# A change to a kernel

A Trainium2 kernel in raw Bass. Each change is traced through the code before it is run; then its result is given, and at the end why.

## The inputs

From the reference program:

~~~python
kernel_name = 'mk_lm_tower_d1_tok_ids1024_r4_4e2a29'
~~~

The reference program's inputs, by name, type and shape:

~~~text
x: int32 [4, 512]
L0_tok_weight: float32 [256, 50257]
L0_tok_bias: float32 [256]
L0_attn_x_r: float32 [1, 1, 256]
L0_attn_x_w: float32 [1, 1, 256]
L0_attn_x_k: float32 [1, 1, 256]
L0_attn_x_v: float32 [1, 1, 256]
L0_attn_x_a: float32 [1, 1, 256]
L0_attn_x_g: float32 [1, 1, 256]
L0_attn_w0: float32 [1, 1, 256]
L0_attn_w1: float32 [256, 64]
L0_attn_w2: float32 [64, 256]
L0_attn_a0: float32 [1, 1, 256]
L0_attn_a1: float32 [256, 64]
L0_attn_a2: float32 [64, 256]
L0_attn_v0: float32 [1, 1, 256]
L0_attn_v1: float32 [256, 32]
L0_attn_v2: float32 [32, 256]
L0_attn_g1: float32 [256, 128]
L0_attn_g2: float32 [128, 256]
L0_attn_k_k: float32 [1, 1, 256]
L0_attn_k_a: float32 [1, 1, 256]
L0_attn_r_k: float32 [4, 64]
L0_attn_Wr: float32 [256, 256]
L0_attn_Wk: float32 [256, 256]
L0_attn_Wv: float32 [256, 256]
L0_attn_Wo: float32 [256, 256]
L0_attn_ln_w: float32 [256]
L0_attn_ln_b: float32 [256]
L0_ffn_w_red: float32 [256, 16]
L0_ffn_wg: float32 [8, 16]
L0_ffn_W1: float32 [8, 256, 512]
L0_ffn_b1: float32 [8, 512]
L0_ffn_W2: float32 [8, 512, 256]
L0_ffn_b2: float32 [8, 256]
~~~

## The kernel

This version passes the check below. Parts that the changes do not touch are left out, as marked.

~~~python
import functools
from contextlib import ExitStack
import concourse.bass as bass
from concourse import mybir
F32 = mybir.dt.float32
U32 = mybir.dt.uint32
ALU = mybir.AluOpType
ACT = mybir.ActivationFunctionType
AX = mybir.AxisListType
B, T, C = 4, 512, 256
H, HS = 4, 64
L = 32
TILES = T // L
CH = 2
SLABS = TILES // CH
BLK = CH * B
NT = BLK * L
UN = CH * H
GR = 2 * H
SL = CH * L
E, HID, G = 8, 512, 16
HC = HID // 128
FT = 4
FN = FT * 128
WB, XB = 3, 6
ROUTE = """esum score scan_t more start tiles end base passed start2 place place2 place3 place_int slot_int slot base_no of_tile owner owner2 spare""".split()
SORTED = TILES + E - 1
DECAY = -0.6065306597126334
LIFT, LN2 = 20, 0.6931471805599453
LN_EPS, GN_EPS, KEY_LEAST = 1e-5, 0.00064, 1e-24
ORDER = """Q.X0:0 F.xn:2 P.norm:1 O.red:-1 R.T0:0 Q.T0:0 P.v:1 R.L0:0 Q.X1:0 P.lv:1 R.T1:0 Q.T1:0 P.lwa:1 R.L1:0 F.xT:2 O.yn:-1 N.st:-2
Q.X2:0 P.vga:1 R.T2:0 F.xx:2 Q.T2:0 R.L2:0 P.key:1 P.wup:1 Q.W0:0 O.zT:-1 P.lg:1 N.rs:-2 Q.X3:0 R.T3:0 P.cum:1 P.vc:1 N.lm:-2 P.decay:1 N.xn:-2
R.T6:-1 Q.T3:0 P.rt:1 R.L3:0 Q.A0:0 P.kP:1 P.ar:1 P.tokk:1 P.bP:1 Q.S0:0 R.T4:0 P.k:2 P.M:1 F.stats:3 F.rstd:3 P.q:1 O.out:-1 R.L6:-1 R.L4:0
Q.W1:0 P.g:1 O.add:-1 R.T5:0 Q.A1:0 P.tokb:1 P.masks:1 Q.S1:0 R.L5:0 O.sq:0 P.r:2 R.T7:-2 R.L7:-2 E.norm:0 E.turn:0 E.fold:0""".split()
EARLY = 2
MIXES = ["x_k", "x_r", "x_v", "x_w", "x_a", "x_g"]
HEADED = ["k_k", "k_a", "a0"]
CONSTS = [("ident", 128), ("ones_bd", 128), ("tri", B * SL), ("within", 2 * L), ("pairs", L), ("eye", L), ("low", 4 * L), ("iota", E),
          ("before", 128), ("tile_rows", TILES), ("tile_no", SORTED), ("slots", 128), ("row_no", TILES), ("spare_no", SORTED), ("mixes", 2 * len(MIXES)), ("headed", 2 * len(HEADED)), ("r_k_of", H),
          ("ln_rows", 2 * C)]
def routed(step):
    return ROUTE.index(step) + 1
def turns():
    steps = [(step[:step.index(":")], int(step[step.index(":") + 1:])) for step in ORDER]
    least, most = min(ahead for _, ahead in steps), max(ahead for _, ahead in steps)
    for turn in range(-most, SLABS - least):
        for step, ahead in steps:
            if 0 <= turn + ahead < SLABS:
                yield step, turn + ahead
def build(nc, table, tokens, tok_bias, consts, W, w1, w2, a1, a2, v1, v2, g1, g2, w_red, wg, W1, W2, b2, kept, out):
    ctx = ExitStack()
    with ctx:
        def sem(name):
            return ctx.enter_context(nc.semaphore(name))
        at = [0]
        WORDS = 52000
        arena = ctx.enter_context(nc.sbuf_tensor("arena", [128, WORDS], F32))
        def carve(*dims):
            n = 1
            for d in dims:
                n *= d
            flat = arena[:, at[0]:at[0] + n]
            at[0] += n
            assert at[0] <= WORDS, at[0]
            if len(dims) == 1:
                return flat
            names = "abcdef"[:len(dims)]
            return flat.rearrange(f"p ({' '.join(names)}) -> p {' '.join(names)}",
                                  **{k: d for k, d in zip(names[:-1], dims[:-1])})
        res = xn2 = carve(TILES, C)
        cst = {}
        consts_at = at[0]
        for name, width in CONSTS:
            cst[name] = carve(width)
        all_consts = arena[:, consts_at:at[0]]
        mixed_by = {name: cst["mixes"][:, 2 * k:2 * k + 2] for k, name in enumerate(MIXES)}
        head_of = {name: cst["headed"][:, 2 * k:2 * k + 2] for k, name in enumerate(HEADED)}
        less_k_a, less_mean, vmean, less_least, lifted_least = carve(2), carve(CH), carve(UN), carve(1), carve(1)
        ln_w, ln_b = cst["ln_rows"][:, 0:C], cst["ln_rows"][:, C:2 * C]
        stats = carve(CH, 6)
        stats2 = carve(TILES, 6)
        moments, moments2 = carve(CH, 2), carve(TILES, 2)
        stdev, rstd = carve(CH), carve(CH)
        stdev2, rstd2, less_mean2 = carve(TILES), carve(TILES), carve(TILES)
        eps_ln, eps_gn, lift = carve(1), carve(1), carve(1)
        ids = carve(TILES).bitcast(U32)
        zero_row = carve(C)
        ident = cst["ident"]
        shared = at[0]
        bias_rows = carve(C)
        w_sb = {k: carve(2, C) for k in "rkvo"}
        w1_sb, a1_sb, v1_sb, g1_sb = carve(2, 64), carve(2, 64), carve(2, 32), carve(2, 128)
        w2_sb, a2_sb, v2_sb, g2_sb = carve(C), carve(C), carve(C), carve(C)
        xn = carve(CH, C)
        xT = carve(2, CH + 1, B * L)
        xx = carve(2, NT).rearrange("p a (b t) -> p a b t", b=BLK)
        mix = [carve(2, NT) for _ in range(3)]
        low_v, low_w, low_a, low_g = carve(NT), carve(NT), carve(NT), carve(NT)
        r, k, kk, ksq, iclr, inv, t1, bn, rk = (carve(GR * SL) for _ in range(9))
        invp, kP, bP = (carve(GR * SL) for _ in range(3))
        prod = [carve(2, B, SL + 1) for _ in range(2)]
        ar = [carve(2, CH, B, 2 * L) for _ in range(2)]
        state = carve(B, 2, HS)
        v, v2nd, vgate, sig_w, gate, rtv = (carve(CH, C) for _ in range(6))
        vsum, rt = carve(UN), carve(UN)
        vc, gw, qg = ([carve(CH, C) for _ in range(2)] for _ in range(3))
        n_b, m_k = ([carve(UN, 2 * L) for _ in range(2)] for _ in range(2))
        k_tok, b_tok = ([carve(UN, HS) for _ in range(2)] for _ in range(2))
        tu = [carve(2, UN, L) for _ in range(2)]
        y_t = carve(UN, L)
        w_s, sa = carve(C), carve(C)
        ysq, yn, z = carve(CH, C), carve(CH, C), carve(CH, C)
        yvar, yrs = carve(UN), carve(UN)
        zT = carve(2, NT)
        attn_end = at[0]
        xT2 = [carve(2, CH * 128) for _ in range(2)]
        xn2_last = carve(CH, C)
        W2_sb = carve(E * HC * C)
        b2_sb = carve(E * C)
        wred_sb, wl = carve(2 * 128), carve(2, E)
        wg_sb, wgn, wgsq, wgT, wgs = carve(G), carve(G), carve(G), carve(E), carve(3)
# ... lines 122 to 142 left out
        ps = ctx.enter_context(nc.psum_tensor("ps", [128, 8, 512], F32))
# ... lines 144 to 147 left out
        rtvb_ok m_ps nb_ok t0_ok u_ok x_ps x_ok t_ps t_ok w_ps w_ok sa_ps sa_ok s_ps y_ps s_ok0 s_sum s_ok1 ysq_ok yvar_ok
        lny_ok yrs_ok yn_ok yg_ok z_ok zT_ps zT_ok o_ps slab_ok zero_ok ffn_in b2_in w2_in stats2_ok mom2_ok sd2_ok rstd2_ok
        lessm2_ok xn2_ok wg_v wg_a wgT_ps wgT_ok wl_ps wl_ok xT2_ps xT2_ok lg2_ps
        logits_ok topv_ok topi_ok topf_ok onehot_ok dif_ok exp_ok ffn_set trash_in res_kept xn2_kept tot_ps wanted_ok slot_ok lists_ps
        lists_ok owner_u w1_in0 w1_in1 w1_in2 xs_in0 xs_in1 xs_in2 xs_in3 xs_in4 xs_in5 xsT_ps xsT_ok h_ps pre_ok act_ok o2_ps ob_ok o2_ok
        o_out0 o_out1""".split()
        s = {n: sem(n) for n in names}
        block = ctx.enter_context(nc.Block())
        def after(engine, name, n, most=None):
            if n > 0:
                engine.wait_ge(s[name], n if most is None else min(n, most))
        def quarter(b):
            return slice(L * b, L * b + L)
        def half(e):
            return slice(HS * e, HS * e + HS)
        def by_group(x):
            return x.rearrange("p (g c t) -> p g c t", g=GR, c=CH)
        def pair(x, h2):
            return x[:, h2 * NT:(h2 + 1) * NT]
        def chunk(x, h2, c):
            return x[:, h2 * NT + c * 128:h2 * NT + (c + 1) * 128]
        def flat(x):
            return x.rearrange("p a b -> p (a b)")
        def per_unit(x):
            return x.rearrange("p c (h i) -> p (c h) i", h=H)
        @block.sync
        def _(sp):
            sp.dma_start(bias_rows, tok_bias[:, :]).then_inc(s["bias_in"], 16)
            sp.dma_start(all_consts, consts[:, :]).then_inc(s["consts_in"], 16)
            sp.dma_start(w_sb["k"], W[1]).then_inc(s["wk_in"], 16)
            sp.dma_start(w_sb["r"], W[0]).then_inc(s["wr_in"], 16)
            sp.dma_start(w_sb["v"], W[2]).then_inc(s["weights_in"], 16)
            for dst, src in ((v1_sb, v1), (w1_sb, w1), (a1_sb, a1), (g1_sb, g1)):
                sp.dma_start(dst, src[:, :, :]).then_inc(s["weights_in"], 16)
            for dst, src, rows in ((w2_sb, w2, 65), (a2_sb, a2, 128), (v2_sb, v2, 33), (g2_sb, g2, 128)):
                sp.dma_start(dst[0:rows, :], src[:, :]).then_inc(s["weights_in"], 16)
            sp.dma_start(w_sb["o"], W[3]).then_inc(s["weights_in"], 16)
            sp.wait_ge(s["zero_ok"], 1)
            sp.dma_start(kept[0:1, :].rearrange("r (w x) -> r w x", w=2), zero_row[0:1, :].unsqueeze(1).broadcast_to([1, 2, C])).then_inc(s["trash_in"], 16)
            sp.dma_start(wred_sb[0:G, :], w_red[:, :]).then_inc(s["ffn_in"], 16)
            sp.dma_start(wg_sb[0:E, :], wg[:, :]).then_inc(s["ffn_in"], 16)
            def keep(i):
                of = kept[1 + i * CH * 128:1 + (i + 1) * CH * 128, :].rearrange("(c p) (w x) -> p c w x", p=128, w=2)
                sp.wait_ge(s["slab_ok"], i + 1)
                sp.dma_start(of[:, :, 1, :], res[:, i * CH:(i + 1) * CH, :]).then_inc(s["res_kept"], 16)
                sp.wait_ge(s["xn2_ok"], i + 1)
                sp.dma_start(of[:, :, 0, :], xn2[:, i * CH:(i + 1) * CH, :] if i < SLABS - 1 else xn2_last).then_inc(s["xn2_kept"], 16)
            keep(0)
            for e in range(E):
                sp.dma_start(W2_sb[:, e * HC * C:(e + 1) * HC * C], W2[e]).then_inc(s["w2_in"], 16)
            sp.dma_start(b2_sb, b2[:, :]).then_inc(s["b2_in"], 16)
            for i in range(1, SLABS):
                keep(i)
            def load_w(q):
                if q >= WB:
                    sp.wait_ge(s["pre_ok"], q - WB + 1)
                e = sp.value_load(owner[0:1, q:q + 1], min_val=0, max_val=E - 1)
                sp.dma_start(W1_s[q % WB], W1[bass.ds(e, 1)].rearrange("e p x -> (e p) x")).then_inc(s[f"w1_in{q % WB}"], 16)
            sp.wait_ge(s["owner_u"], 1)
            for q in range(SORTED):
                load_w(q)
            for b in range(2):
                sp.wait_ge(s[f"o_out{b}"], 16 * ((SORTED + 1 - b) // 2))
        @block.gpsimd
        def _(pool):
            P = nc.gpsimd
            pool.dma_start(ids, tokens[:, :]).then_inc(s["ids_in"], 16)
            pool.wait_ge(s["ids_in"], 16)
            for t in range(TILES):
                pool.indirect_dma_start(out=res[:, t, :], out_offset=None, in_=table[:, :],
                                        in_offset=bass.IndirectOffsetOnAxis(ap=ids[:, t:t + 1], axis=0)
                                        ).then_inc(s[f"rows_in{t // CH}" if t < 2 * CH else "rows_in"], 16)
            pool.wait_ge(s["consts_in"], 16)
            pool.wait_ge(s["bias_in"], 16)
            def emit(step, i):
                n, par = i + 1, i % 2
                if step == "F.stats":
                    pool.wait_ge(s["biased"], n)
                    rows = res[:, i * CH:(i + 1) * CH, :]
                    P.tensor_tensor(rows, rows, bias_rows.unsqueeze(1).broadcast_to([128, CH, C]), ALU.add).then_inc(s["res_ok"], 1)
                elif step == "P.lv":
                    pool.wait_ge(s["v_ok"], n)
                    P.tensor_tensor(v2nd, v, v, ALU.subtract).then_inc(s["vd_ok"], 1)
                elif step == "P.vga":
                    pool.wait_ge(s["vg_ok"], n)
                    pool.wait_ge(s["vd_ok"], n)
                    P.tensor_tensor(v2nd, v2nd, vgate, ALU.mult).then_inc(s["vs_ok"], 1)
                    pool.wait_ge(s["vs_ok"], n)
                    P.tensor_tensor(v2nd, v2nd, v, ALU.add).then_inc(s["v2_ok"], 1)
                elif step == "P.g":
                    P.tensor_tensor(gw[par], gate, ln_w.unsqueeze(1).broadcast_to([128, CH, C]), ALU.mult)
                elif step == "P.vc":
                    pool.wait_ge(s["vmean_ok"], n)
                    P.tensor_tensor(per_unit(vc[par]), per_unit(v2nd), vmean.unsqueeze(2).broadcast_to([128, UN, HS]), ALU.subtract).then_inc(s["vc_ok"], 1)
                elif step == "P.q":
                    pool.wait_ge(s["rt_ok"], n)
                    P.tensor_tensor(per_unit(rtv), per_unit(v2nd), rt.unsqueeze(2).broadcast_to([128, UN, HS]), ALU.mult).then_inc(s["rtv_ok"], 1)
                    pool.wait_ge(s["rtv_ok"], n)
                    P.tensor_tensor(rtv, rtv, ln_b.unsqueeze(1).broadcast_to([128, CH, C]), ALU.add).then_inc(s["rtvb_ok"], 1)
                    pool.wait_ge(s["rtvb_ok"], n)
                    pool.wait_ge(s["g_ok"], n)
                    P.tensor_tensor(qg[par], rtv, gate, ALU.mult)
                elif step == "O.yn":
                    pool.wait_ge(s["yn_ok"], n)
                    P.tensor_tensor(yn, yn, gw[par], ALU.mult).then_inc(s["yg_ok"], 1)
                    pool.wait_ge(s["yg_ok"], n)
                    P.tensor_tensor(z, yn, qg[par], ALU.add).then_inc(s["z_ok"], 1)
            for step, i in turns():
                emit(step, i)
            def fetch(q):
                pool.indirect_dma_start(out=x_s[q % XB].rearrange("p w x -> p (w x)"), out_offset=None, in_=kept[:, :],
                                        in_offset=bass.IndirectOffsetOnAxis(ap=rows_u[:, q:q + 1], axis=0)
                                        ).then_inc(s[f"xs_in{q % XB}"], 16)
            pool.wait_ge(s["trash_in"], 16)
            pool.wait_ge(s["xn2_kept"], 16 * SLABS)
            pool.wait_ge(s["res_kept"], 16 * SLABS)
            pool.wait_ge(s["lists_ok"], 1)
            for q in range(XB):
# ... lines 266 to 274 left out
        def _(act):
            A = nc.scalar
# ... lines 277 to 279 left out
            def emit(step, i):
                n, par = i + 1, i % 2
                if step == "F.rstd":
                    act.wait_ge(s["mom1_ok"], n)
                    A.activation(stdev[:, 0:CH], moments[:, 0:CH, 1], ACT.Ln, bias=eps_ln).then_inc(s["sd1_ok"], 1)
                    act.wait_ge(s["sd1_ok"], n)
                    A.activation(rstd[:, 0:CH], stdev[:, 0:CH], ACT.Exp, scale=-0.5).then_inc(s["rstd1_ok"], 1)
                elif step == "F.xn":
                    act.wait_ge(s["lessm_ok"], n)
                    for c in range(CH):
                        last = A.activation(xn[:, c, :], xn[:, c, :], ACT.Identity, scale=rstd[:, c:c + 1], bias=less_mean[:, c:c + 1])
                    last.then_inc(s["xn_ok"], 1)
                elif step == "F.xT":
                    after(act, "mix_ok", 6 * i)
                    A.copy(xT[:, :, 0, :], xT[:, :, CH, :]).then_inc(s["xT_carry"], 1)
                    act.wait_ge(s["xT_carry"], n)
                    act.wait_ge(s["xT_ps"], n)
                    A.copy(xT[:, :, 1:CH + 1, :], ps[:, 0, :].rearrange("p (a c t) -> p a c t", a=2, c=CH)).then_inc(s["xT_ok"], 1)
                elif step == "P.k":
                    act.wait_ge(s["k_ps"], n)
# ... lines 300 to 309 left out
                elif step == "P.v":
                    A.preload_act_table_set("sigmoid_and_others")
                    act.wait_ge(s["v_ps"], n)
                    A.copy(flat(v), ps[:, 3, :]).then_inc(s["v_ok"], 1)
                elif step == "P.lv":
                    act.wait_ge(s["lv_ps"], n)
                    A.copy(low_v[0:32, :], ps[0:32, 0, 0:NT]).then_inc(s["lv_ok"], 1)
                elif step == "P.lwa":
                    act.wait_ge(s["lwa_ps"], n)
                    A.activation(low_w[0:64, :], ps[0:64, 1, 0:NT], ACT.Tanh)
                    A.copy(low_a[64:128, :], ps[64:128, 1, 0:NT]).then_inc(s["la_ok"], 1)
                elif step == "P.vga":
                    act.wait_ge(s["vga_ps"], n)
                    for h2 in range(2):
# ... lines 324 to 329 left out
                    A.activation(flat(vgate), ps[:, 2, :], ACT.Sigmoid).then_inc(s["vg_ok"], 1)
                elif step == "P.wup":
                    act.wait_ge(s["wup_ps"], n)
                    A.activation(flat(sig_w), ps[:, 3, :], ACT.Sigmoid).then_inc(s["sig_ok"], 1)
                elif step == "P.lg":
                    act.wait_ge(s["lg_ps"], n)
                    A.activation(low_g, ps[:, 0, 0:NT], ACT.Sigmoid)
                    A.preload_act_table_set("natural_log_exp_and_others")
                elif step == "P.g":
                    act.wait_ge(s["g_ps"], n)
                    A.copy(flat(gate), ps[:, 0, :]).then_inc(s["g_ok"], 1)
                elif step == "P.decay":
                    act.wait_ge(s["cum_ps"], n)
                    for h2 in range(2):
# ... lines 344 to 354 left out
                elif step == "P.rt":
                    act.wait_ge(s["rt_ps"], n)
                    after(act, "rtv_ok", i)
                    A.copy(rt, ps[:, 1, 0:UN]).then_inc(s["rt_ok"], 1)
                elif step == "P.tokk":
                    act.wait_ge(s["tokk_ps"], n)
# ... lines 361 to 413 left out
                elif step == "O.zT":
                    act.wait_ge(s["zT_ps"], n)
                    A.copy(flat(zT), ps[:, 7, :]).then_inc(s["zT_ok"], 1)
            for step, i in turns():
                emit(step, i)
# ... lines 419 to 421 left out
            def copy_x(q):
                b = q % 2
                act.wait_ge(s["xsT_ps"], q + 1)
                if q >= 2:
                    act.wait_ge(s["h_ps"], q - 1)
                nc.scalar.copy(x_sT[b], ps[:, b, 0:256].rearrange("p (a t) -> p a t", a=2)).then_inc(s["xsT_ok"], 1)
            def gelu_h(q):
                act.wait_ge(s["pre_ok"], q + 1)
                nc.scalar.activation(hT[q % 2], h_pre[q % 2], ACT.Gelu).then_inc(s["act_ok"], 1)
# ... lines 431 to 439 left out
        def _(dve):
            V = nc.vector
# ... lines 442 to 459 left out
            dve.wait_ge(s["consts_in"], 16)
            V.tensor_scalar(less_k_a, head_of["k_a"], -1.0, 1.0, ALU.mult, ALU.add).then_inc(s["zeroed"], 1)
            dve.wait_ge(s["bias_in"], 16)
            state_by = state.rearrange("p (b e) h i -> p e b (h i)", e=2)
            ps_state = ps[:, 6:8, 0:C].rearrange("p e (b x) -> p e b x", b=2)
            def mixed(j):
                for p in range(2):
                    last = V.scalar_tensor_tensor(out=mix[j % 3][:, p, :], in0=xx[:, p].rearrange("p b t -> p (b t)"),
                                                  scalar=mixed_by[MIXES[j]][:, p:p + 1],
                                                  in1=xT[:, p, 1:CH + 1, :].rearrange("p c t -> p (c t)"),
                                                  op0=ALU.mult, op1=ALU.add)
                return last
            def emit(step, i):
                n, par = i + 1, i % 2
                t_m, u_m = tu[par][:, 0], tu[par][:, 1]
                if step == "F.stats":
                    dve.wait_ge(*((s["rows_in"], 16 * (TILES - 2 * CH)) if i > 1 else (s[f"rows_in{i}"], 16 * CH)))
                    V.tensor_tensor(xn, res[:, i * CH:(i + 1) * CH, :], bias_rows.unsqueeze(1).broadcast_to([128, CH, C]), ALU.add).then_inc(s["biased"], 1)
                    dve.wait_ge(s["biased"], n)
                    for c in range(CH):
# ... lines 480 to 485 left out
                elif step == "F.xn":
                    dve.wait_ge(s["rstd1_ok"], n)
                    V.scalar_tensor_tensor(out=less_mean, in0=moments[:, 0:CH, 0], scalar=-1.0, in1=rstd[:, 0:CH], op0=ALU.mult, op1=ALU.mult).then_inc(s["lessm_ok"], 1)
                elif step == "F.xx":
                    dve.wait_ge(s["xT_ok"], n)
                    xb = xT.rearrange("p a c (b t) -> p a (c b) t", t=L)
                    V.tensor_tensor(xx[:, :, :, 1:L], xb[:, :, B:B + BLK, 0:L - 1], xb[:, :, B:B + BLK, 1:L], ALU.subtract)
                    V.tensor_tensor(xx[:, :, :, 0:1], xb[:, :, 0:BLK, L - 1:L], xb[:, :, B:B + BLK, 0:1], ALU.subtract).then_inc(s["xx_ok"], 1)
                    dve.wait_ge(s["xx_ok"], n)
                    mixed(0).then_inc(s["mix_ok"], 1)
# ... lines 496 to 522 left out
                elif step == "P.kP":
                    dve.wait_ge(s["invp_ok"], n)
                    V.tensor_tensor(kP, k, invp, ALU.mult).then_inc(s["kP_ok"], 1)
                elif step == "P.bP":
                    V.tensor_tensor(bP, bn, invp, ALU.mult).then_inc(s["bP_ok"], 1)
                elif step == "P.vc":
                    dve.wait_ge(s["v2_ok"], n)
# ... lines 530 to 532 left out
                elif step == "P.masks":
# ... lines 534 to 540 left out
                    dve.wait_ge(s["t0_ok"], 2 * i + 1)
                    V.tensor_tensor(t_0, t_0, cst["eye"].unsqueeze(1).broadcast_to([128, UN, L]), ALU.add).then_inc(s["t0_ok"], 1)
                    dve.wait_ge(s["t0_ok"], 2 * i + 2)
                    V.transpose(flat(u_0), flat(t_0)).then_inc(s["u_ok"], 1)
# ... lines 545 to 548 left out
                elif step == "Q.T0":
                    dve.wait_ge(s["t_ps"], 4 * i + 1)
                    V.tensor_tensor(flat(t_m), ps[:, 6, 0:UN * L], flat(t_m), ALU.add).then_inc(s["t_ok"], 1)
                    dve.wait_ge(s["t_ok"], 4 * i + 1)
                    V.transpose(flat(u_m), flat(t_m)).then_inc(s["u_ok"], 1)
# ... lines 554 to 557 left out
                elif step == "Q.T1":
                    dve.wait_ge(s["t_ps"], 4 * i + 2)
                    V.tensor_tensor(flat(t_m), ps[:, 6, 0:UN * L], flat(t_m), ALU.add).then_inc(s["t_ok"], 1)
                    dve.wait_ge(s["t_ok"], 4 * i + 2)
                    V.transpose(flat(u_m), flat(t_m)).then_inc(s["u_ok"], 1)
# ... lines 563 to 566 left out
                elif step == "Q.T2":
                    dve.wait_ge(s["t_ps"], 4 * i + 3)
                    V.tensor_tensor(flat(t_m), ps[:, 6, 0:UN * L], flat(t_m), ALU.add).then_inc(s["t_ok"], 1)
                    dve.wait_ge(s["t_ok"], 4 * i + 3)
                    V.transpose(flat(u_m), flat(t_m)).then_inc(s["u_ok"], 1)
# ... lines 572 to 575 left out
                elif step == "Q.T3":
                    dve.wait_ge(s["t_ps"], 4 * i + 4)
                    V.tensor_tensor(flat(t_m), ps[:, 6, 0:UN * L], flat(t_m), ALU.add).then_inc(s["t_ok"], 1)
                elif step == "Q.S0":
                    dve.wait_ge(s["s_ps"], 2 * i + 1)
                    V.tensor_tensor(state_by, ps_state, state_by, ALU.add).then_inc(s["s_ok0"], 1)
                elif step == "Q.S1":
                    dve.wait_ge(s["s_ps"], 2 * i + 2)
                    V.tensor_tensor(state_by, ps_state, state_by, ALU.add).then_inc(s["s_sum"], 1)
                    dve.wait_ge(s["s_sum"], n)
                    whole = prod[par][:, :, :, SL:SL + 1].rearrange("p h b x -> p b h x").broadcast_to([128, B, 2, HS])
                    V.tensor_tensor(state, state, whole, ALU.mult).then_inc(s["s_ok1"], 1)
                elif step == "O.red":
                    dve.wait_ge(s["ysq_ok"], n)
                    V.reduce_sum(yvar, per_unit(ysq), axis=AX.X).then_inc(s["yvar_ok"], 1)
                elif step == "O.yn":
                    dve.wait_ge(s["yrs_ok"], n)
                    V.scalar_tensor_tensor(out=per_unit(yn), in0=ps[:, 5, :].rearrange("p (u x) -> p u x", u=UN), scalar=1.0,
                                           in1=yrs.unsqueeze(2).broadcast_to([128, UN, HS]), op0=ALU.mult, op1=ALU.mult).then_inc(s["yn_ok"], 1)
                elif step == "O.add":
                    dve.wait_ge(s["res_ok"], n)
                    dve.wait_ge(s["o_ps"], n)
                    rows = res[:, i * CH:(i + 1) * CH, :].rearrange("p t c -> p (t c)")
                    V.tensor_tensor(rows, ps[:, 7, :], rows, ALU.add).then_inc(s["slab_ok"], 1)
                elif step == "N.st":
                    dve.wait_ge(s["slab_ok"], n)
                    for t in range(i * CH, (i + 1) * CH):
                        last = V.bn_stats(stats2[:, t, :], res[:, t, :])
# ... lines 604 to 607 left out
                    last.then_inc(s["mom2_ok"], 1)
                elif step == "N.lm":
                    rows = slice(i * CH, (i + 1) * CH)
                    dve.wait_ge(s["rstd2_ok"], n)
                    V.scalar_tensor_tensor(out=less_mean2[:, rows], in0=moments2[:, rows, 0], scalar=-1.0, in1=rstd2[:, rows], op0=ALU.mult,
                                           op1=ALU.mult).then_inc(s["lessm2_ok"], 1)
                elif step[:3] == "R.L" and i == SLABS - 1:
                    j = int(step[3:])
                    ours = range(j * CH, (j + 1) * CH)
                    rows = slice(j * CH, (j + 1) * CH)
                    dve.wait_ge(s["lg2_ps"], j + 1)
                    V.tensor_copy(logits[:, rows, :], ps[:, 2 + j % 2, 0:CH * E].rearrange("p (t e) -> p t e", e=E)).then_inc(s["logits_ok"], 1)
                    dve.wait_ge(s["logits_ok"], j + 1)
                    for t in ours:
                        last = V.max(top[:, t, :], logits[:, t, :])
                    last.then_inc(s["topv_ok"], 1)
                    dve.wait_ge(s["topv_ok"], j + 1)
# ... lines 625 to 630 left out
                    V.tensor_tensor(onehot[:, rows, :], cst["iota"].unsqueeze(1).broadcast_to([128, CH, E]),
                                    topf[:, rows].unsqueeze(2).broadcast_to([128, CH, E]), ALU.is_equal).then_inc(s["onehot_ok"], 1)
                elif step == "E.norm" and i == EARLY:
                    dve.wait_ge(s["ffn_in"], 32)
                    V.tensor_tensor(wgsq[0:E, :], wg_sb[0:E, :], wg_sb[0:E, :], ALU.mult).then_inc(s["wg_v"], 1)
                    dve.wait_ge(s["wg_v"], 1)
                    V.reduce_sum(wgs[0:E, 0:1], wgsq[0:E, :], axis=AX.X).then_inc(s["wg_v"], 1)
                    dve.wait_ge(s["wg_v"], 2)
                    V.tensor_scalar(wgs[0:E, 1:2], wgs[0:E, 0:1], 1e-8, None, ALU.max).then_inc(s["wg_v"], 1)
                elif step == "E.turn" and i == EARLY:
                    dve.wait_ge(s["wg_a"], 2)
                    V.tensor_scalar(wgn[0:E, :], wg_sb[0:E, :], wgs[0:E, 2:3], None, ALU.mult).then_inc(s["wg_v"], 1)
# ... lines 643 to 651 left out
            dve.wait_ge(s["tot_ps"], 1)
            V.tensor_tensor_scan(upto_t.rearrange("p e t -> p (e t)"), keep_e, ps[:, 4, 128:256], 0.0, ALU.mult, ALU.add).then_inc(s["route"], 1)
            dve.wait_ge(s["route"], routed("scan_t"))
            V.tensor_tensor(more, cst["tile_rows"].unsqueeze(1).broadcast_to([128, E, TILES]),
# ... lines 656 to 659 left out
            dve.wait_ge(s["route"], routed("tiles"))
            V.tensor_tensor_scan(end_e, ones_sb[:, 0:E], tiles_e, 0.0, ALU.mult, ALU.add).then_inc(s["route"], 1)
            dve.wait_ge(s["route"], routed("end"))
            V.tensor_tensor(base_e, end_e, tiles_e, ALU.subtract).then_inc(s["route"], 1)
# ... lines 664 to 666 left out
            V.scalar_tensor_tensor(out=start_t, in0=base_e.unsqueeze(2).broadcast_to([128, E, TILES]), scalar=128.0, in1=start_t,
                                   op0=ALU.mult, op1=ALU.add).then_inc(s["route"], 1)
            dve.wait_ge(s["route"], routed("start2"))
            V.tensor_tensor(place_e, ps[:, 4, 0:128].rearrange("p (t e) -> p t e", e=E), start_t.rearrange("p e t -> p t e"),
                            ALU.add).then_inc(s["route"], 1)
            dve.wait_ge(s["route"], routed("place"))
            V.tensor_tensor(place_e, place_e, onehot, ALU.mult).then_inc(s["route"], 1)
            dve.wait_ge(s["route"], routed("place2"))
            V.reduce_sum(place_f, place_e, axis=AX.X).then_inc(s["route"], 1)
            dve.wait_ge(s["route"], routed("place3"))
            V.tensor_copy(place_u, place_f).then_inc(s["route"], 1)
            dve.wait_ge(s["route"], routed("place_int"))
            V.tensor_scalar(slot_u, place_u, 127, None, ALU.bitwise_and).then_inc(s["route"], 1)
            dve.wait_ge(s["route"], routed("slot_int"))
            V.tensor_copy(slot_f, slot_u).then_inc(s["route"], 1)
            dve.wait_ge(s["route"], routed("slot"))
            V.tensor_tensor(first_f, place_f, slot_f, ALU.subtract).then_inc(s["route"], 1)
            dve.wait_ge(s["route"], routed("base_no"))
            V.scalar_tensor_tensor(out=of_tile, in0=cst["tile_no"].unsqueeze(1).broadcast_to([128, TILES, SORTED]), scalar=128.0,
                                   in1=first_f.unsqueeze(2).broadcast_to([128, TILES, SORTED]), op0=ALU.mult, op1=ALU.is_equal).then_inc(s["route"], 1)
            dve.wait_ge(s["route"], routed("of_tile"))
            V.tensor_tensor(wanted[:, :, 0, :], of_tile, cst["row_no"].unsqueeze(2).broadcast_to([128, TILES, SORTED]), ALU.mult)
            V.tensor_tensor(wanted[:, :, 1, :], of_tile, score.unsqueeze(2).broadcast_to([128, TILES, SORTED]), ALU.mult).then_inc(s["wanted_ok"], 1)
            for t in range(0, TILES, FT):
                V.tensor_tensor(at_slot[:, t:t + FT, :], cst["slots"].unsqueeze(1).broadcast_to([128, FT, 128]),
                                slot_f[:, t:t + FT].unsqueeze(2).broadcast_to([128, FT, 128]), ALU.is_equal).then_inc(s["slot_ok"], 1)
            V.reduce_sum(owner_f, passed, axis=AX.X).then_inc(s["route"], 1)
            dve.wait_ge(s["route"], routed("owner"))
            V.tensor_scalar(owner_f, owner_f, float(E - 1), None, ALU.min).then_inc(s["route"], 1)
            dve.wait_ge(s["route"], routed("owner2"))
            V.tensor_copy(owner, owner_f).then_inc(s["owner_u"], 1)
            dve.wait_ge(s["lists_ps"], 1)
            V.tensor_copy(rows_u, ps[:, 5, 0:SORTED]).then_inc(s["lists_ok"], 1)
            V.tensor_copy(row_score, ps[:, 5, SORTED:2 * SORTED]).then_inc(s["lists_ok"], 1)
            V.scalar_tensor_tensor(out=spare_f, in0=ps[:, 5, 0:SORTED], scalar=0.0, in1=cst["spare_no"], op0=ALU.is_equal, op1=ALU.mult).then_inc(s["route"], 1)
            dve.wait_ge(s["route"], routed("spare"))
            V.tensor_tensor(out_u, ps[:, 5, 0:SORTED], spare_f, ALU.add).then_inc(s["lists_ok"], 1)
            def pre(q):
                b = q % 2
                dve.wait_ge(s["h_ps"], q + 1)
                V.tensor_tensor(h_pre[b], ps[:, 2 + b, :].rearrange("p (m t) -> p m t", m=HC),
                                W1_s[q % WB][:, 2 * HID:2 * HID + HC].unsqueeze(2).broadcast_to([128, HC, 128]), ALU.add).then_inc(s["pre_ok"], 1)
            def result(q):
                b = q % 2
                e = dve.value_load(owner[0:1, q:q + 1], min_val=0, max_val=E - 1)
                dve.wait_ge(s["o2_ps"], q + 1)
                V.tensor_tensor(o_b[b], ps[:, 6 + b, 0:C], b2_sb[:, bass.ds(e * C, C)], ALU.add).then_inc(s["ob_ok"], 1)
                dve.wait_ge(s["ob_ok"], q + 1)
                if q >= 2:
                    dve.wait_ge(s[f"o_out{b}"], 16 * (q // 2))
                V.scalar_tensor_tensor(out=o_s[b], in0=o_b[b], scalar=row_score[:, q:q + 1], in1=x_s[q % XB][:, 1, :], op0=ALU.mult,
                                       op1=ALU.add).then_inc(s["o2_ok"], 1)
            dve.wait_ge(s["b2_in"], 16)
            dve.wait_ge(s["lists_ok"], 2)
            pre(0)
            for q in range(SORTED):
                if q + 1 < SORTED:
                    pre(q + 1)
                result(q)
        @block.tensor
        def _(pe):
            pe.wait_ge(s["consts_in"], 16)
            pe.wait_ge(s["zeroed"], 1)
            mul = functools.partial(nc.tensor.matmul, skip_group_check=True)
            tri_1 = cst["tri"].rearrange("p (b x) -> p b x", b=B)[:, :, 0:L]
            r_k_of = cst["r_k_of"]
            def headed(w, src, bank):
                for h2 in range(2):
                    for kt in range(2):
                        last = mul(pair(ps[:, bank, :], h2), w[:, kt, h2 * 128:(h2 + 1) * 128], src[:, kt, :], start=kt == 0, stop=kt == 1)
                return last
            def by_token(w, src, bank):
                for c in range(CH):
                    for kt in range(2):
                        last = mul(ps[:, bank, c * C:(c + 1) * C], src[:, kt, c * 128:(c + 1) * 128], w[:, kt, :], start=kt == 0, stop=kt == 1)
                return last
            def up_by_token(w, src, bank, rows):
                for c in range(CH):
                    last = mul(ps[:, bank, c * C:(c + 1) * C], src[0:rows, c * 128:(c + 1) * 128], w[0:rows, :], start=True, stop=True)
                return last
            def to_tokens(src, bank):
                for c in range(CH):
                    for h2 in range(2):
                        last = nc.tensor.transpose(ps[:, bank, c * C + h2 * 128:c * C + (h2 + 1) * 128], chunk(src, h2, c), ident)
                return last
            def emit(step, i):
                n, par = i + 1, i % 2
                t_m, u_m = tu[par][:, 0], tu[par][:, 1]
                if step == "F.xT":
                    pe.wait_ge(s["xn_ok"], n)
                    after(pe, "lv_ok", i)
                    for p in range(2):
                        for c in range(CH):
                            last = nc.tensor.transpose(ps[:, 0, p * NT + c * 128:p * NT + (c + 1) * 128], xn[:, c, p * 128:(p + 1) * 128], ident)
                    last.then_inc(s["xT_ps"], 1)
                elif step == "P.k":
                    if i == 0:
                        pe.wait_ge(s["wk_in"], 16)
# ... lines 765 to 773 left out
                elif step == "P.v":
# ... lines 775 to 777 left out
                    by_token(w_sb["v"], mix[2], 3).then_inc(s["v_ps"], 1)
                elif step == "P.lv":
                    if i == EARLY + 2:
                        pe.wait_ge(s["wl_ok"], 1)
                    for kt in range(2):
                        last = mul(ps[0:32, 0, 0:NT], v1_sb[:, kt, :], mix[2][:, kt, :], start=kt == 0, stop=kt == 1)
                    last.then_inc(s["lv_ps"], 1)
                elif step == "P.lwa":
                    pe.wait_ge(s["mix_ok"], 6 * i + 5)
                    pe.wait_ge(s["nmax_ok"], n)
# ... lines 788 to 790 left out
                    last.then_inc(s["lwa_ps"], 1)
                elif step == "P.vga":
                    pe.wait_ge(s["la_ok"], n)
                    for c in range(CH):
                        mul(ps[:, 2, c * C:(c + 1) * C], low_v[0:33, c * 128:(c + 1) * 128], v2_sb[0:33, :], start=True, stop=True)
                        last = mul(pair(ps[:, 1, :], c), a2_sb[64:128, c * 128:(c + 1) * 128], low_a[64:128, :], start=True, stop=True)
                    last.then_inc(s["vga_ps"], 1)
                elif step == "P.wup":
                    up_by_token(w2_sb, low_w, 3, 65).then_inc(s["wup_ps"], 1)
                elif step == "P.lg":
                    after(pe, "xT_ok", i + 2, 1 * SLABS)
                    for kt in range(2):
                        last = mul(ps[:, 0, 0:NT], g1_sb[:, kt, :], mix[2][:, kt, :], start=kt == 0, stop=kt == 1)
                    last.then_inc(s["lg_ps"], 1)
                elif step == "P.g":
                    pe.wait_ge(s["tokk_ok"], n)
                    up_by_token(g2_sb, low_g, 0, 128).then_inc(s["g_ps"], 1)
                elif step == "P.cum":
                    pe.wait_ge(s["sig_ok"], n)
                    for h2 in range(2):
                        mul(pair(ps[:, 2, :], h2), sig_w[:, 0, h2 * 128:(h2 + 1) * 128], cst["tri"], start=True, stop=False)
                        last = mul(pair(ps[:, 2, :], h2)[:, 128:256], sig_w[:, 1, h2 * 128:(h2 + 1) * 128], cst["tri"][:, 0:128], start=False, stop=True)
                    last.then_inc(s["cum_ps"], 1)
                elif step == "P.norm":
                    pe.wait_ge(s["sq_ok"], n)
                    after(pe, "tokb_ok", i)
                    mul(ps[:, 1, :], cst["ones_bd"], ksq, start=True, stop=True).then_inc(s["nrm_ps"], 1)
                elif step == "P.rt":
                    pe.wait_ge(s["rk_ok"], n)
                    for c in range(CH):
                        for h2 in range(2):
                            last = mul(ps[:, 1, c * H + 2 * h2:c * H + 2 * h2 + 2], chunk(rk, h2, c), r_k_of[:, 2 * h2:2 * h2 + 2], start=True, stop=True)
                    last.then_inc(s["rt_ps"], 1)
                elif step == "P.tokk":
                    pe.wait_ge(s["kP_ok"], n)
                    to_tokens(kP, 0).then_inc(s["tokk_ps"], 1)
                elif step == "P.tokb":
                    after(pe, "kk_ok", i + 2, 1 * SLABS)
                    to_tokens(bP, 1).then_inc(s["tokb_ps"], 1)
                elif step == "P.M":
                    pe.wait_ge(s["bP_ok"], n)
                    for hp in range(2):
                        for part, (src, bank) in enumerate(((bP, 2), (kP, 3))):
                            if hp:
                                pe.wait_ge(s["m_half"], 2 * i + part + 1)
                            for c in range(CH):
                                for h in (hp, hp + 2):
                                    for b in range(B):
                                        u = c * H + h
                                        last = mul(ps[quarter(b), bank, u * 2 * L:(u + 1) * 2 * L], chunk(src, h // 2, c)[half(hp), quarter(b)],
                                                   ar[par][half(hp), h // 2, c, b, :], start=True, stop=True)
                            if not hp:
                                last.then_inc(s["m_half"], 1)
                    last.then_inc(s["m_ps"], 1)
                elif step == "Q.X0":
                    pe.wait_ge(s["u_ok"], 4 * i + 1)
                    for u in range(UN):
# ... lines 848 to 850 left out
                    last.then_inc(s["x_ps"], 1)
                elif step == "Q.T0":
                    pe.wait_ge(s["x_ok"], 4 * i + 1)
                    for u in range(UN):
# ... lines 855 to 1048 left out
                elif step[:3] == "R.T" and i == SLABS - 1:
                    j = int(step[3:])
                    pe.wait_ge(s["xn2_ok"], j + 1)
                    if j < 2:
                        pe.wait_ge(s["g_ok" if j == 0 else "tokb_ok"], SLABS)
                    else:
                        pe.wait_ge(s["xT2_ok"], j - 1)
# ... lines 1056 to 1076 left out
                elif step == "O.out":
                    after(pe, "s_ok0", i + 2, 1 * SLABS)
                    pe.wait_ge(s["zT_ok"], n)
                    by_token(w_sb["o"], zT, 7).then_inc(s["o_ps"], 1)
            for step, i in turns():
                emit(step, i)
            mm = nc.tensor.matmul
            pe.wait_ge(s["onehot_ok"], SLABS)
            mm(ps[:, 4, 0:128], cst["before"], onehot.rearrange("p t e -> p (t e)"), start=True, stop=True)
            mm(ps[:, 4, 128:256], ones_sb, onehot.rearrange("p t e -> p e t"), start=True, stop=True).then_inc(s["tot_ps"], 1)
# ... lines 1087 to 1093 left out
            def up_x(q):
                b = q % 2
                pe.wait_ge(s[f"xs_in{q % XB}"], 16 * (q // XB + 1))
                if q >= 2:
                    pe.wait_ge(s["xsT_ok"], q - 1)
                for p in range(2):
                    last = nc.tensor.transpose(ps[:, b, p * 128:(p + 1) * 128], x_s[q % XB][:, 0, p * 128:(p + 1) * 128], ident)
                last.then_inc(s["xsT_ps"], 1)
            def up_h(q):
                b = q % 2
                pe.wait_ge(s[f"w1_in{q % WB}"], 16 * (q // WB + 1))
                pe.wait_ge(s["xsT_ok"], q + 1)
                if q >= 2:
                    pe.wait_ge(s["pre_ok"], q - 1)
                for m in range(HC):
                    for p in range(2):
                        last = mm(ps[:, 2 + b, m * 128:(m + 1) * 128], W1_s[q % WB][:, p * HID + m * 128:p * HID + (m + 1) * 128], x_sT[b][:, p, :],
                                  start=p == 0, stop=p == 1)
                last.then_inc(s["h_ps"], 1)
            def down_h(q, e):
                b = q % 2
                pe.wait_ge(s["act_ok"], q + 1)
                if q >= 2:
                    pe.wait_ge(s["ob_ok"], q - 1)
                for m in range(HC):
                    last = mm(ps[:, 6 + b, 0:C], hT[b][:, m, :], W2_sb[:, bass.ds(e * (HC * C) + m * C, C)], start=m == 0, stop=m == HC - 1)
                last.then_inc(s["o2_ps"], 1)
# ... lines 1121 to 1131 left out
def kernel(**inputs):
# ... lines 1133 to 1136 left out
    P = "L0_attn_"
    def two(w):
        return np.ascontiguousarray(w.reshape(2, 128, -1).transpose(1, 0, 2))
# ... lines 1140 to 1185 left out
    args = [nc.dram_tensor(name, value.shape, mybir.dt.from_np(value.dtype), kind="ExternalInput").ap()
            for name, value in arrays.items()]
    args.append(nc.dram_tensor("kept", (TILES * 128 + 1, 2 * C), F32, kind="Internal").ap())
    args.append(nc.dram_tensor("out", ((TILES + SORTED) * 128 + 1, C), F32, kind="ExternalOutput").ap())
# ... lines 1190 to 1193 left out
~~~

## The check

Each version is built for the chip and then run in the instruction-level simulator with its race detector on. The run must end, and the outputs must be finite and agree with the reference within bounds. A version can fail by a data race, a semaphore race, a deadlock, NaN or inf, wrong values, a read of memory that it has not written, or a refusal by the build. The simulator fills memory that was never written with NaN and refuses most reads of bytes that still belong to an earlier tile.

## Change 1, to the kernel above

~~~diff
--- before.py
+++ after.py
@@ -28,10 +28,16 @@
 DECAY = -0.6065306597126334
 LIFT, LN2 = 20, 0.6931471805599453
 LN_EPS, GN_EPS, KEY_LEAST = 1e-5, 0.00064, 1e-24
-ORDER = """Q.X0:0 F.xn:2 P.norm:1 O.red:-1 R.T0:0 Q.T0:0 P.v:1 R.L0:0 Q.X1:0 P.lv:1 R.T1:0 Q.T1:0 P.lwa:1 R.L1:0 F.xT:2 O.yn:-1 N.st:-2
-Q.X2:0 P.vga:1 R.T2:0 F.xx:2 Q.T2:0 R.L2:0 P.key:1 P.wup:1 Q.W0:0 O.zT:-1 P.lg:1 N.rs:-2 Q.X3:0 R.T3:0 P.cum:1 P.vc:1 N.lm:-2 P.decay:1 N.xn:-2
-R.T6:-1 Q.T3:0 P.rt:1 R.L3:0 Q.A0:0 P.kP:1 P.ar:1 P.tokk:1 P.bP:1 Q.S0:0 R.T4:0 P.k:2 P.M:1 F.stats:3 F.rstd:3 P.q:1 O.out:-1 R.L6:-1 R.L4:0
-Q.W1:0 P.g:1 O.add:-1 R.T5:0 Q.A1:0 P.tokb:1 P.masks:1 Q.S1:0 R.L5:0 O.sq:0 P.r:2 R.T7:-2 R.L7:-2 E.norm:0 E.turn:0 E.fold:0""".split()
+ORDER = """Q.X0:0 F.xn:2 P.norm:1 O.red:-1 Q.T0:0 P.v:1 Q.X1:0 P.lv:1 Q.T1:0 P.lwa:1 F.xT:2 O.yn:-1 N.st:-2
+Q.X2:0 P.vga:1 F.xx:2 Q.T2:0 P.key:1 P.wup:1 Q.W0:0 O.zT:-1 P.lg:1 N.rs:-2 Q.X3:0 P.cum:1 P.vc:1 N.lm:-2 P.decay:1 N.xn:-2
+Q.T3:0 P.rt:1 Q.A0:0 P.kP:1 P.ar:1 P.tokk:1 P.bP:1 Q.S0:0 P.k:2 P.M:1 F.stats:3 F.rstd:3 P.q:1 O.out:-1
+Q.W1:0 P.g:1 O.add:-1 Q.A1:0 P.tokb:1 P.masks:1 Q.S1:0 O.sq:0 P.r:2 E.norm:0 E.turn:0 E.fold:0""".split()
+FIRST = """Q.X0:0 F.xn:2 P.norm:1 O.red:-1 Q.T0:0 P.v:1 Q.X1:0 P.lv:1 Q.T1:0 P.lwa:1 F.xT:2 O.yn:-1 N.st:-2
+Q.X2:0 P.vga:1 F.xx:2 Q.T2:0 P.key:1 P.wup:1 Q.W0:0 O.zT:-1 P.lg:1 N.rs:-2 Q.X3:0 P.cum:1 P.vc:1 N.lm:-2 P.decay:1 N.xn:-2
+Q.T3:0 P.rt:1 Q.A0:0 P.kP:1 P.ar:1 P.tokk:1 P.bP:1 Q.S0:0 P.k:2 P.M:1 F.stats:3 F.rstd:3 P.q:1 O.out:-1
+Q.W1:0 P.g:1 O.add:-1 Q.A1:0 P.tokb:1 P.masks:1 Q.S1:0 O.sq:0 P.r:2 E.norm:0 E.turn:0 E.fold:0""".split()
+LAST = """Q.X0:0 O.red:-1 R.T0:0 Q.T0:0 R.L0:0 Q.X1:0 O.yn:-1 R.T5:-1 R.T1:0 Q.T1:0 R.L1:0 R.L5:-1 N.st:-2 Q.X2:0 R.T2:0 Q.T2:0 R.L2:0 N.rs:-2 Q.W0:0 Q.X3:0 R.T3:0
+O.zT:-1 N.lm:-2 R.L6:-2 N.xn:-2 Q.T3:0 R.L3:0 Q.A0:0 R.T4:0 O.out:-1 Q.S0:0 O.add:-1 R.T6:-1 Q.W1:0 Q.A1:0 R.L4:0 Q.S1:0 O.sq:0 R.T7:-2 R.L7:-2""".split()
 EARLY = 2
 MIXES = ["x_k", "x_r", "x_v", "x_w", "x_a", "x_g"]
 HEADED = ["k_k", "k_a", "a0"]
@@ -41,12 +47,12 @@
 def routed(step):
     return ROUTE.index(step) + 1
 def turns():
-    steps = [(step[:step.index(":")], int(step[step.index(":") + 1:])) for step in ORDER]
-    least, most = min(ahead for _, ahead in steps), max(ahead for _, ahead in steps)
-    for turn in range(-most, SLABS - least):
-        for step, ahead in steps:
-            if 0 <= turn + ahead < SLABS:
-                yield step, turn + ahead
+    first, middle, last = ([(step[:step.index(":")], int(step[step.index(":") + 1:])) for step in order] for order in (FIRST, ORDER, LAST))
+    ahead = [n for _, n in first + middle + last]
+    for turn in range(-max(ahead), SLABS - min(ahead)):
+        for step, n in first if turn < 0 else middle if turn < SLABS - 1 else last:
+            if 0 <= turn + n < SLABS:
+                yield step, turn + n
 def build(nc, table, tokens, tok_bias, consts, W, w1, w2, a1, a2, v1, v2, g1, g2, w_red, wg, W1, W2, b2, kept, out):
     ctx = ExitStack()
     with ctx:
@@ -192,12 +198,18 @@
                 sp.dma_start(of[:, :, 1, :], res[:, i * CH:(i + 1) * CH, :]).then_inc(s["res_kept"], 16)
                 sp.wait_ge(s["xn2_ok"], i + 1)
                 sp.dma_start(of[:, :, 0, :], xn2[:, i * CH:(i + 1) * CH, :] if i < SLABS - 1 else xn2_last).then_inc(s["xn2_kept"], 16)
-            keep(0)
-            for e in range(E):
+            def load_w2(e):
                 sp.dma_start(W2_sb[:, e * HC * C:(e + 1) * HC * C], W2[e]).then_inc(s["w2_in"], 16)
-            sp.dma_start(b2_sb, b2[:, :]).then_inc(s["b2_in"], 16)
-            for i in range(1, SLABS):
+            for i in range(SLABS):
+                sp.wait_ge(s["slab_ok"], i + 1)
+                if 1 <= i < 5:
+                    load_w2(2 * i - 2)
+                elif 5 <= i < 7:
+                    cols = slice((i - 5) * E * C // 2, (i - 4) * E * C // 2)
+                    sp.dma_start(b2_sb[:, cols], b2[:, cols]).then_inc(s["b2_in"], 16)
                 keep(i)
+                if 1 <= i < 5:
+                    load_w2(2 * i - 1)
             def load_w(q):
                 if q >= WB:
                     sp.wait_ge(s["pre_ok"], q - WB + 1)
@@ -716,7 +728,7 @@
                     dve.wait_ge(s[f"o_out{b}"], 16 * (q // 2))
                 V.scalar_tensor_tensor(out=o_s[b], in0=o_b[b], scalar=row_score[:, q:q + 1], in1=x_s[q % XB][:, 1, :], op0=ALU.mult,
                                        op1=ALU.add).then_inc(s["o2_ok"], 1)
-            dve.wait_ge(s["b2_in"], 16)
+            dve.wait_ge(s["b2_in"], 32)
             dve.wait_ge(s["lists_ok"], 2)
             pre(0)
             for q in range(SORTED):
~~~

### Trace

1. Hunks in order.
- `ORDER` loses its `R.*` steps. New `FIRST` has the same text as the new `ORDER`. New `LAST` holds the steps of the final turns in a new sequence.
- `turns()` picks `first` for turn < 0, `middle` for turn < SLABS - 1, else `last`. This sets the instruction order on PE, ACT, DVE and Pool.
- SP: `load_w2(e)` and `b2_sb` in two column halves are placed among the `keep(i)` calls, behind waits on `slab_ok`. Touched: `W2_sb`, `b2_sb`, `w2_in`, `b2_in`.
- DVE: `dve.wait_ge(s["b2_in"], 32)` instead of 16.

2. Turn range. TILES = 512 // 32 = 16 and SLABS = 8. The offsets run from -2 to 3, so the turns are -3..9, as before. `FIRST` serves -3..-1, `ORDER` 0..6, `LAST` 7..9.

3. Does every step still run once for each slab? Offsets +1, +2 and +3 reach i = 7 at turns 6, 5 and 4, so `LAST` needs none of them. Offset 0 needs turn 7 once more, offset -1 turns 7 and 8, offset -2 turns 7, 8 and 9. `LAST` names Q.X0..X3, Q.T0..T3, Q.W0/W1, Q.A0/A1, Q.S0/S1, O.sq, O.red, O.yn, O.zT, O.out, O.add, N.st, N.rs, N.lm and N.xn. `E.*` acts only at i == EARLY = 2, which is turn 2. No step is lost.

4. R steps act only under `i == SLABS - 1`. Offset 0 puts T0..T4 and L0..L4 in turn 7; offset -1 puts T5, L5 and T6 in turn 8; offset -2 puts L6, T7 and L7 in turn 9. Dropping them from `ORDER` loses nothing, since they had i = 7 only from turn 7 on. The sequence T0 L0 T1 L1 ... T5 L5 T6 L6 T7 L7 keeps j ascending for `dve.wait_ge(s["lg2_ps"], j + 1)`.

5. Are the `xn2_ok` waits of R.T met? `pe.wait_ge(s["xn2_ok"], j + 1)`: T4 in turn 7 needs 5, which N.xn for i = 4 gives in turn 6. T5 in turn 8 needs 6, from N.xn i = 5 in turn 7. T6 needs 7, from N.xn i = 6, listed before it in turn 8. T7 needs 8, from N.xn i = 7, before it in turn 9. T0 waits for `g_ok` 8 and T1 for `tokb_ok` 8, both fed by offset +1 steps of turn 6. These close.

6. New relative orders inside `LAST` against the old list. The old list had `Q.A0:0 ... Q.S0:0 ... O.out:-1 ... Q.W1:0 ... O.add:-1 ... Q.A1:0`. `LAST` has `Q.A0:0 R.T4:0 O.out:-1 Q.S0:0 O.add:-1 R.T6:-1 Q.W1:0 Q.A1:0`. So O.out of the previous slab now precedes Q.S0 of the current one. O.add precedes Q.W1, and O.zT follows Q.X3.

7. Does any wait depend on Q.S0 preceding O.out? PE's O.out reads `after(pe, "s_ok0", i + 2, 1 * SLABS)`, which waits for min(i + 2, 8). The printed increment of `s_ok0` is DVE's Q.S0: `V.tensor_tensor(state_by, ps_state, state_by, ALU.add).then_inc(s["s_ok0"], 1)`, one per slab.
- First trip: turn 1, `ORDER`, O.out i = 0 waits for 2. Q.S0 of i = 0 and i = 1 are both listed earlier, so it is met.
- Middle trip: turn 4, O.out i = 3 waits for 5. Q.S0 i = 4 is earlier in the same turn, so it is met.
- Turn 7, `LAST`: O.out has i = 6 and waits for min(8, 8) = 8. The eighth increment comes from Q.S0 with i = 7, which `LAST` lists after O.out.

8. Can DVE give the eighth increment while PE stands at O.out? DVE's Q.S0 for i = 7 begins with `dve.wait_ge(s["s_ps"], 2 * i + 1)`, that is 15. Seven slabs with S0 and S1 make 14 increments, and the fifteenth is the first state product of slab 7. That product is a matmul into `ps_state = ps[:, 6:8, 0:C]`, and only TensorE makes matmuls. PE's own Q.S0 branch is among the left-out lines 855 to 1048. Every engine walks the same `turns()` and dispatches on the same step name, so by the naming the increment belongs to PE's Q.S0, which follows O.out on PE.

9. Could PE pass the O.out wait or run Q.S0 first? The wait is a sequencer wait in PE's own stream, and the Trainium skill states that MATMULs start and complete in program order, with only LDWEIGHTS pulled ahead. So PE stops at `s_ok0 >= 8` with the count at 7, DVE stops at `s_ps >= 15` with the count at 14, and neither moves. The one escape would be a hidden PE branch that issues slab 7's first state product before O.out, for instance under Q.A0. No printed line shows that.

10. Why the wait exists also fits: O.out writes `ps[:, 7, :]` and `ps_state` includes bank 7, so O.out must follow DVE's read of the state sum. The cap at SLABS relieves only i = 7, not i = 6. Turn 8 would be satisfied at 8, but turn 7 is reached first.

11. The SP hunk. Experts: i = 1 issues 0 and 1, i = 2 issues 2 and 3, i = 3 issues 4 and 5, i = 4 issues 6 and 7, so all eight are loaded. Halves of `b2_sb`: E * C // 2 = 1024, giving columns 0..1024 at i = 5 and 1024..2048 at i = 6. Two increments of 16 make the 32 that DVE waits for, and only the full sum is waited on. The operands are plain column slices. The extra `slab_ok` wait duplicates the first wait in `keep`. The reads of `w2_in` are left out, but its total stays 128. This part closes, though SP's later slabs never arrive if PE stops.

12. Does O.add before Q.W1 hurt on DVE? Q.S0 precedes O.add there, and O.add waits for `o_ps`, which PE's O.out supplies. DVE is already stopped at Q.S0, so this adds nothing earlier.

13. Weighing. The step sets, the R indices and the SP loads hold. The fault met first is in turn 7: PE's O.out (i = 6) needs `s_ok0` = 8, which needs the Q.S0 that PE issues later. It holds on every schedule, subject only to the left-out Q.S0 branch. The forecast is a deadlock.

Verdict before the run: it deadlocks (chance of passing: 10 in 100).

### Result

The version deadlocked.

~~~text
DeadlockException: Deadlock detected!
simulate(): machine quiescent with 13 timeline(s) still parked — deadlock:
  Core 0: DVE waits for PE, PE waits for DVE.
  Core 0: DVE is stuck at I-2527 (TensorTensor, kernel.py:593): s_ps (Sem182) is 14 and must be >= 15. PE I-8566 (Matmult, kernel.py:976) would add 1, but comes 36 instructions after I-8528, where PE is stuck; 1 more instruction would add to it.
  Core 0: PE is stuck at I-8528 (EventSemaphore, just before kernel.py:753): s_ok0 (Sem184) is 7 and must be >= 8. DVE I-2527 (TensorTensor, kernel.py:593) would add 1, but DVE is stuck at it.
  Core 0: PL is stuck at I-700 (TensorTensor, kernel.py:264): yn_ok (Sem191) is 7 and must be >= 8. DVE I-2550 (TensorScalar
~~~

## Trying a fix

Steps 7 to 9 found it: PE parks at O.out with `s_ok0` 7 of 8, DVE at line 593 with `s_ps` 14 of 15. The increment for DVE is PE I-8566, 36 instructions later. In `LAST`, `Q.S0:0` must precede `O.out:-1`.

~~~diff
--- before.py
+++ after.py
@@ -38,5 +38,5 @@
 Q.W1:0 P.g:1 O.add:-1 Q.A1:0 P.tokb:1 P.masks:1 Q.S1:0 O.sq:0 P.r:2 E.norm:0 E.turn:0 E.fold:0""".split()
 LAST = """Q.X0:0 O.red:-1 R.T0:0 Q.T0:0 R.L0:0 Q.X1:0 O.yn:-1 R.T5:-1 R.T1:0 Q.T1:0 R.L1:0 R.L5:-1 N.st:-2 Q.X2:0 R.T2:0 Q.T2:0 R.L2:0 N.rs:-2 Q.W0:0 Q.X3:0 R.T3:0
-O.zT:-1 N.lm:-2 R.L6:-2 N.xn:-2 Q.T3:0 R.L3:0 Q.A0:0 R.T4:0 O.out:-1 Q.S0:0 O.add:-1 R.T6:-1 Q.W1:0 Q.A1:0 R.L4:0 Q.S1:0 O.sq:0 R.T7:-2 R.L7:-2""".split()
+O.zT:-1 N.lm:-2 R.L6:-2 N.xn:-2 Q.T3:0 R.L3:0 Q.A0:0 R.T4:0 Q.S0:0 O.out:-1 O.add:-1 R.T6:-1 Q.W1:0 Q.A1:0 R.L4:0 Q.S1:0 O.sq:0 R.T7:-2 R.L7:-2""".split()
 EARLY = 2
 MIXES = ["x_k", "x_r", "x_v", "x_w", "x_a", "x_g"]
~~~

In turn 7 PE now issues the first state product before O.out, so DVE can raise `s_ok0` to 8 and PE can go on. Bank 7 keeps its order of state sum, O.out and O.add, as in `ORDER`. No count changes. The risk is a second fault in the later part of turn 7 or in turns 8 and 9, where the moved R steps meet left-out waits. A pass is likely. Chance of passing: 79 in 100.

The patched version passed the check.

The run confirms that placing `Q.S0:0` before `O.out:-1` is enough, with `O.add:-1` still before `Q.W1:0`; the patched version was not run on a chip. The patch cures the fault and gives up only O.out ahead of Q.S0. Lowering O.out's wait instead would not do: DVE's `Q.S0` stands ahead of its `O.add` and needs PE's next state product, which writes part of bank 7. PE would overwrite O.out's result before `O.add` reads it, or deadlock if its left-out Q.S0 branch waits for `O.add`. No run tests the R moves or the SP hunk alone.

## Why change 1 failed

The deciding rule comes from the code and the message: an in-order stream cannot pass a wait whose increment depends on an instruction that it issues later. The old `ORDER` carried the same look-ahead wait safely because `Q.S0:0` stood before `O.out:-1`. A chip would hang too (not run); the Trainium skill's page on hangs lists unsatisfiable semaphore waits as a cause.

The trace in hindsight. Steps 7 to 9 decided it. "Every engine" in step 8 is too wide: SP does not walk `turns()`, which changes nothing here. Step 8 rested on PE's left-out Q.S0 branch, placed by its name, and step 9 left open a hidden early product; the message's place for the next add to `s_ps`, behind the stuck wait, settles both. The set of steps in `LAST`, the split of `b2_sb` and the eight W2 loads, cleared in steps 3 and 11, stand unchanged in the patched version. So does step 12's `O.add` before `Q.W1`, which the passing run includes.

To carry over. When a change reorders the shared step list that several engines walk, recompute each wait whose place against the steps that feed it has changed, above all one that looks a slab ahead, such as `after(pe, "s_ok0", i + 2, ...)`. Check that whatever the waiting engine itself must issue for the last increment still comes before the wait.
